# Layer-norm statistics through the aggregate instruction, with the transposed activations evacuated by the Scalar engine and the routing schedule shifted

A Trainium2 kernel in raw Bass, reviewed for correctness before it was run.

## The reference

~~~python
import numpy as np
import jax
import jax.numpy as jnp
def _softmax(x, axis=-1):
    return jax.nn.softmax(x, axis=axis)
def _gelu(x):
    return jax.nn.gelu(x, approximate=True)
def _silu(x):
    return jax.nn.silu(x)
def _sigmoid(x):
    return jax.nn.sigmoid(x)
def _layernorm(x, axis=-1, eps=1e-05):
    m = jnp.mean(x, axis=axis, keepdims=True)
    v = jnp.var(x, axis=axis, keepdims=True)
    return (x - m) / jnp.sqrt(v + eps)
def _scatter_add(tgt, idx, src, axis=0):
    return tgt.at[idx].add(src)
def _segment_sum(src, seg, n):
    return jax.ops.segment_sum(src, seg, n)
kernel_name = 'mk_macaron_d1_jaxref_r8_ceed17'
def setup_inputs(seed: int=0):
    np.random.seed(seed)
    _w = jnp.asarray
    def _L0_attn_setup():
        import jax, jax.numpy as jnp
        import numpy as np
        D_MODEL = 128
        N_HEADS = 32
        HEAD_DIM = D_MODEL // N_HEADS
        EPS = 1e-05
        key = jax.random.key(seed)
        ks = jax.random.split(key, 6)
        B, S = (2, 256)
        scale = 1.0 / np.sqrt(D_MODEL)
        return {'x': jax.random.normal(ks[0], (B, S, D_MODEL), dtype=jnp.float32), 'Wqkv_w': jax.random.normal(ks[1], (3 * D_MODEL, D_MODEL), dtype=jnp.float32) * scale, 'Wqkv_b': jax.random.normal(ks[2], (3 * D_MODEL,), dtype=jnp.float32) * 0.01, 'gn_w': jnp.ones((D_MODEL,), dtype=jnp.float32), 'gn_b': jnp.zeros((D_MODEL,), dtype=jnp.float32), 'out_w': jax.random.normal(ks[3], (D_MODEL, D_MODEL), dtype=jnp.float32) * scale, 'out_b': jax.random.normal(ks[4], (D_MODEL,), dtype=jnp.float32) * 0.01}
    _L0_attn_in = _L0_attn_setup()
    def _L0_ffn_setup():
        import jax, jax.numpy as jnp
        import numpy as np
        B, S, D = (1, 256, 128)
        E, F = (16, 128)
        NG, TKG, K = (4, 2, 4)
        NSH = 2
        SCALE = 2.5
        STD = 0.02
        EPG = E // NG
        def _route(x_flat, router_w, bias):
            logits = x_flat.astype(jnp.float32) @ router_w.T
            scores = jax.nn.sigmoid(logits)
            s = scores + bias[None, :]
            sg = s.reshape(-1, NG, EPG)
            group_score = jax.lax.top_k(sg, 2)[0].sum(-1)
            gidx = jax.lax.top_k(group_score, TKG)[1]
            gmask = jnp.sum(jax.nn.one_hot(gidx, NG, dtype=jnp.float32), axis=1) > 0
            emask = jnp.repeat(gmask, EPG, axis=1)
            masked = jnp.where(emask, s, -1.0)
            topk_idx = jax.lax.top_k(masked, K)[1]
            tw = jnp.take_along_axis(scores, topk_idx, axis=1)
            tw = tw / (tw.sum(-1, keepdims=True) + 1e-20)
            tw = tw * SCALE
            return (topk_idx, tw)
        key = jax.random.key(seed)
        ks = jax.random.split(key, 8)
        return {'hidden_states': jax.random.normal(ks[0], (B, S, D), jnp.float32), 'router_w': jax.random.normal(ks[1], (E, D), jnp.float32) * STD, 'bias': jnp.zeros((E,), jnp.float32), 'gate_w': jax.random.normal(ks[2], (E, D, F), jnp.float32) * STD, 'up_w': jax.random.normal(ks[3], (E, D, F), jnp.float32) * STD, 'down_w': jax.random.normal(ks[4], (E, F, D), jnp.float32) * STD, 'sh_gate_w': jax.random.normal(ks[5], (D, NSH * F), jnp.float32) * STD, 'sh_up_w': jax.random.normal(ks[6], (D, NSH * F), jnp.float32) * STD, 'sh_down_w': jax.random.normal(ks[7], (NSH * F, D), jnp.float32) * STD}
    _L0_ffn_in = _L0_ffn_setup()
    _d = {'L0_attn_x': _L0_attn_in['x'], 'L0_attn_Wqkv_w': _L0_attn_in['Wqkv_w'], 'L0_attn_Wqkv_b': _L0_attn_in['Wqkv_b'], 'L0_attn_gn_w': _L0_attn_in['gn_w'], 'L0_attn_gn_b': _L0_attn_in['gn_b'], 'L0_attn_out_w': _L0_attn_in['out_w'], 'L0_attn_out_b': _L0_attn_in['out_b'], 'L0_ffn_router_w': _L0_ffn_in['router_w'], 'L0_ffn_bias': _L0_ffn_in['bias'], 'L0_ffn_gate_w': _L0_ffn_in['gate_w'], 'L0_ffn_up_w': _L0_ffn_in['up_w'], 'L0_ffn_down_w': _L0_ffn_in['down_w'], 'L0_ffn_sh_gate_w': _L0_ffn_in['sh_gate_w'], 'L0_ffn_sh_up_w': _L0_ffn_in['sh_up_w'], 'L0_ffn_sh_down_w': _L0_ffn_in['sh_down_w']}
    _x0 = _d['L0_attn_x']
    _d['L0_attn_x'] = jax.random.normal(jax.random.fold_in(jax.random.key(seed), 1), (4, 1024, 128), dtype=_x0.dtype)
    del _x0
    return _d
def reference(L0_attn_x, L0_attn_Wqkv_w, L0_attn_Wqkv_b, L0_attn_gn_w, L0_attn_gn_b, L0_attn_out_w, L0_attn_out_b, L0_ffn_router_w, L0_ffn_bias, L0_ffn_gate_w, L0_ffn_up_w, L0_ffn_down_w, L0_ffn_sh_gate_w, L0_ffn_sh_up_w, L0_ffn_sh_down_w):
    def _L0_attn_ref(x, Wqkv_w, Wqkv_b, gn_w, gn_b, out_w, out_b):
        import jax, jax.numpy as jnp
        import numpy as np
        D_MODEL = 128
        N_HEADS = 32
        HEAD_DIM = D_MODEL // N_HEADS
        EPS = 1e-05
        B, S, Dm = x.shape
        H, Dh = (N_HEADS, HEAD_DIM)
        qkv = x @ Wqkv_w.T + Wqkv_b
        qkv = qkv.reshape(B, S, 3, H, Dh)
        q, k, v = (qkv[:, :, 0], qkv[:, :, 1], qkv[:, :, 2])
        a = jnp.einsum('bthd,bshd->bhts', q, k)
        ctx = jnp.einsum('bhts,bshd->bthd', a, v)
        g = ctx.transpose(0, 2, 3, 1)
        mean = g.mean(axis=(2, 3), keepdims=True)
        var = ((g - mean) ** 2).mean(axis=(2, 3), keepdims=True)
        gh = (g - mean) * jax.lax.rsqrt(var + EPS)
        gh = gh * gn_w.reshape(H, Dh, 1) + gn_b.reshape(H, Dh, 1)
        ctx = gh.transpose(0, 3, 1, 2).reshape(B, S, Dm)
        return ctx @ out_w.T + out_b
    def _L0_ffn_ref(hidden_states, router_w, bias, gate_w, up_w, down_w, sh_gate_w, sh_up_w, sh_down_w):
        import jax, jax.numpy as jnp
        import numpy as np
        B, S, D = (1, 256, 128)
        E, F = (16, 128)
        NG, TKG, K = (4, 2, 4)
        NSH = 2
        SCALE = 2.5
        STD = 0.02
        EPG = E // NG
        def _route(x_flat, router_w, bias):
            logits = x_flat.astype(jnp.float32) @ router_w.T
            scores = jax.nn.sigmoid(logits)
            s = scores + bias[None, :]
            sg = s.reshape(-1, NG, EPG)
            group_score = jax.lax.top_k(sg, 2)[0].sum(-1)
            gidx = jax.lax.top_k(group_score, TKG)[1]
            gmask = jnp.sum(jax.nn.one_hot(gidx, NG, dtype=jnp.float32), axis=1) > 0
            emask = jnp.repeat(gmask, EPG, axis=1)
            masked = jnp.where(emask, s, -1.0)
            topk_idx = jax.lax.top_k(masked, K)[1]
            tw = jnp.take_along_axis(scores, topk_idx, axis=1)
            tw = tw / (tw.sum(-1, keepdims=True) + 1e-20)
            tw = tw * SCALE
            return (topk_idx, tw)
        x = hidden_states.reshape(-1, D)
        topk_idx, tw = _route(x, router_w, bias)
        combine = (jax.nn.one_hot(topk_idx, E, dtype=tw.dtype) * tw[..., None]).sum(1)
        h = jnp.einsum('td,edf->etf', x, gate_w)
        u = jnp.einsum('td,edf->etf', x, up_w)
        y = jnp.einsum('etf,efd->etd', jax.nn.silu(h) * u, down_w)
        routed = jnp.einsum('etd,te->td', y, combine)
        sh = jax.nn.silu(x @ sh_gate_w) * (x @ sh_up_w) @ sh_down_w
        return (routed + sh).reshape(hidden_states.shape)
    x = L0_attn_x
    x = x + 0.5 * _L0_ffn_ref(_layernorm(x, axis=-1), L0_ffn_router_w, L0_ffn_bias, L0_ffn_gate_w, L0_ffn_up_w, L0_ffn_down_w, L0_ffn_sh_gate_w, L0_ffn_sh_up_w, L0_ffn_sh_down_w)
    x = x + _L0_attn_ref(_layernorm(x, axis=-1), L0_attn_Wqkv_w, L0_attn_Wqkv_b, L0_attn_gn_w, L0_attn_gn_b, L0_attn_out_w, L0_attn_out_b)
    x = x + 0.5 * _L0_ffn_ref(_layernorm(x, axis=-1), L0_ffn_router_w, L0_ffn_bias, L0_ffn_gate_w, L0_ffn_up_w, L0_ffn_down_w, L0_ffn_sh_gate_w, L0_ffn_sh_up_w, L0_ffn_sh_down_w)
    return x
_drawn_inputs = setup_inputs
def setup_inputs(seed=0):
    import zlib
    import numpy as np
    out = dict(_drawn_inputs(seed))
    spreads = {'L0_attn_gn_w': (1.0, 0.2), 'L0_attn_gn_b': (0.0, 0.1), 'L0_ffn_bias': (0.0, 0.8)}
    factors = {'L0_attn_Wqkv_b': 8.0,
     'L0_attn_out_b': 7.93,
     'L0_ffn_router_w': 8.0,
     'L0_ffn_gate_w': 8.0,
     'L0_ffn_up_w': 8.0,
     'L0_ffn_down_w': 8.0,
     'L0_ffn_sh_gate_w': 8.0,
     'L0_ffn_sh_up_w': 8.0,
     'L0_ffn_sh_down_w': 8.0}
    for name, (base, spread) in spreads.items():
        noise = np.random.default_rng([zlib.crc32(name.encode()), seed]).standard_normal(out[name].shape)
        drawn = base * np.exp(spread * noise) if base else spread * noise
        out[name] = jnp.asarray(drawn.astype(out[name].dtype))
    for name, factor in factors.items():
        out[name] = (out[name] * factor).astype(out[name].dtype)
    return out
~~~

## The kernel before

This version passed the check below.

Parts that the change does not touch are left out, as marked.

~~~python
from contextlib import ExitStack
import concourse.bass as bass
from concourse import mybir
F32 = mybir.dt.float32
F32R = mybir.dt.float32r
U32 = mybir.dt.uint32
ALU = mybir.AluOpType
ACT = mybir.ActivationFunctionType
AX = mybir.AxisListType
P = 128
HEAD = 4
EPS = 1e-5
GROUPS, PER_GROUP = 4, 4
TOP_GROUPS, TOP_K = 2, 4
ROUTED_SCALE = 2.5
SHARED = 2
BLOCK = 512
TILES = BLOCK // P
NEAR_ZERO = 2.0 ** -24
def macaron_kernel(nc, x, Wqkv_w, Wqkv_b, gn_w, gn_b, out_w, out_b, router_w, bias,
                   gate_w, up_w, down_w, sh_gate_w, sh_up_w, sh_down_w, out):
    BATCH, SEQ, D = x.shape
    E = router_w.shape[0]
    UNITS = SHARED + E
    PAIR = 2 * UNITS
    BT = SEQ // P
    NBLK = BATCH * SEQ // BLOCK
    STEPS = 2 * NBLK
    PAIRS = STEPS // 2
    LAST = PAIRS - 1
    ATT0, ATT1 = 2, BATCH + 2
    LAG = 4
    TS = 2
    SLOTS = 4
    ESEM = 4
    CSEM = 2
    AHEAD = 10
    ROUTE_OPS = 27
    CONSTS = 12
    IDENT_AT = 4
    ATT_OPS = 20
# ... lines 42 to 45 left out
    with ctx:
        def sb(name, shape, dt=F32):
            return ctx.enter_context(nc.sbuf_tensor(name, shape, dt))
        def pb(name):
            return ctx.enter_context(nc.psum_tensor(name, [P, 512], F32))
        def sem(name):
            return ctx.enter_context(nc.semaphore(name))
        X = sb("X", [P, BATCH * BT, P])
        W_in = sb("W_in", [P, UNITS, 3, P])
        W_hi = sb("W_hi", [P, UNITS, 3, P], F32R)
        W_lo = sb("W_lo", [P, UNITS, 3, P], F32R)
        XT = sb("XT", [P, BLOCK])
        XT_hi = sb("XT_hi", [P, 2, BLOCK], F32R)
        XT_lo = sb("XT_lo", [P, 2, BLOCK], F32R)
        S = sb("S", [P, 2, BLOCK])
        T = sb("T", [P, TS, BLOCK])
        A = sb("A", [P, SLOTS, BLOCK])
        A_hi = sb("A_hi", [P, SLOTS, BLOCK], F32R)
        A_lo = sb("A_lo", [P, SLOTS, BLOCK], F32R)
        CB = sb("CB", [P, E, BLOCK])
        YT = sb("YT", [P, BLOCK])
        bst = sb("bst", [P, TILES, 6])
        parts = sb("parts", [P, 5, TILES])
        nmean = sb("nmean", [P, TILES])
        vareps = sb("vareps", [P, TILES])
        rstd = sb("rstd", [P, TILES])
        shift = sb("shift", [P, TILES])
        XN = sb("XN", [P, TILES, P])
        lg = sb("lg", [P, TILES, E])
        near = sb("near", [P, TILES, E])
        sil = sb("sil", [P, TILES, E])
        rcl = sb("rcl", [P, TILES, E])
        score = sb("score", [P, TILES, E])
        sel = sb("sel", [P, TILES, E])
        hi2 = sb("hi2", [P, TILES * GROUPS, 2])
# ... lines 81 to 99 left out
        CT = sb("CT", [E * TILES, P])
# ... lines 101 to 109 left out
        RT = sb("RT", [P, E])
# ... lines 111 to 129 left out
        XA = sb("XA", [P, BT, P + 1])
        XAT = sb("XAT", [P, BT, P])
        GS = sb("GS", [P, P + 1])
# ... lines 133 to 140 left out
        AT = sb("AT", [P, P + 1])
# ... lines 142 to 160 left out
        yP = pb("yP")
        prepP = pb("prepP")
        backP = pb("backP")
        attP = pb("attP")
        combT = nc.dram_tensor("combT", [STEPS, E, BLOCK], F32, kind="Internal").ap()
        x_first, x_rest = sem("x_first"), sem("x_rest")
        w_in = [sem(f"w_in{i}") for i in range(1 + E // ESEM)]
        router_in, small_in = sem("router_in"), sem("small_in")
        const_seq = sem("const_seq")
        w_hi_done, w_lo_done, w_lo_late = sem("w_hi_done"), sem("w_lo_done"), sem("w_lo_late")
        setup_psum, setup_sb = sem("setup_psum"), sem("setup_sb")
        gate_done, up_done, down_done = sem("gate_done"), sem("up_done"), sem("down_done")
        silu_done, mul_done = sem("silu_done"), sem("mul_done")
        gate_weighted = sem("gate_weighted")
        high_done, low_done = sem("high_done"), sem("low_done")
        y_copied, y_back, x_updated = sem("y_copied"), sem("y_back"), sem("x_updated")
        stats_seq, rstd_ready, xn_ready = sem("stats_seq"), sem("rstd_ready"), sem("xn_ready")
        xt_done, xt_hi_ready, xt_lo_ready = sem("xt_done"), sem("xt_hi_ready"), sem("xt_lo_ready")
        xt_ready = sem("xt_ready")
        logits_done, silu_route, route_seq = sem("logits_done"), sem("silu_route"), sem("route_seq")
        norm_seq = sem("norm_seq")
        z_ready, row_added = sem("z_ready"), sem("row_added")
        ct_done, ct_ready, ct_stored = sem("ct_done"), sem("ct_ready"), sem("ct_stored")
        cb_in = [sem(f"cb_in{i}") for i in range(E // CSEM)]
        stored = sem("stored")
        att_seq = sem("att_seq")
        att_pow = sem("att_pow")
        att_pe = sem("att_pe")
        att_act = sem("att_act")
        xa_ready = sem("xa_ready")
        attended = sem("attended")
        block = ctx.enter_context(nc.Block())
        def gate_left(step, w):
# ... lines 194 to 252 left out
        @block.gpsimd
        def _(pool):
            def split_low(unit):
                pool.wait_ge(w_hi_done, unit + 1)
                pool.tensor_tensor(W_lo[:, unit, :, :], W_in[:, unit, :, :],
                                   W_hi[:, unit, :, :].bitcast(F32),
                                   ALU.subtract).then_inc(w_lo_done, 1)
            def split_activations(n, slot):
                pool.wait_ge(high_done, n + 1)
                pool.tensor_tensor(A_lo[:, slot, :], A[:, slot, :], A_hi[:, slot, :].bitcast(F32),
                                   ALU.subtract).then_inc(low_done, 1)
            def step_rstd(t):
                pool.wait_ge(stats_seq, 4 * (t + 1))
                pool.tensor_tensor(rstd[:, :], vareps[:, :], half[:, 0:TILES],
                                   ALU.pow).then_inc(rstd_ready, 1)
                pool.wait_ge(rstd_ready, 2 * t + 1)
                pool.tensor_tensor(shift[:, :], nmean[:, :], rstd[:, :], ALU.mult).then_inc(rstd_ready, 1)
            def next_low(t, q):
                pool.wait_ge(xt_hi_ready, t + 1)
                pool.tensor_tensor(XT_lo[:, q, :], XT[:, :], XT_hi[:, q, :].bitcast(F32),
                                   ALU.subtract).then_inc(xt_lo_ready, 1)
            pool.memset(ident[:, :], 0.0).then_inc(const_seq, 1)
            pool.memset(half[:, :], -0.5).then_inc(const_seq, 1)
            pool.memset(ones[:, :], 1.0).then_inc(const_seq, 1)
            pool.wait_ge(const_seq, 3)
            pool.affine_select(out=ident[:, :], in_=ident[:, :], compare_op=ALU.not_equal, fill=1.0,
                               base=0, pattern=[[-1, P]], channel_multiplier=1).then_inc(const_seq, 1)
            step_rstd(0)
            pool.memset(before[:, :, :, :], 1.0).then_inc(const_seq, 1)
            pool.memset(XA[:, :, :], 1.0).then_inc(const_seq, 1)
            pool.memset(blk1[:, :], 1.0).then_inc(const_seq, 1)
# ... lines 284 to 295 left out
            pool.affine_select(out=heads, in_=heads, compare_op=ALU.is_ge, fill=0.0, base=HEAD - 1,
                               pattern=[[HEAD, P // HEAD], [0, HEAD]],
                               channel_multiplier=-1).then_inc(const_seq, 1)
            def pair(p, first, attention, last):
                n = PAIR * p
                for u in range(PAIR):
                    w, s = u % UNITS, u // UNITS
                    early = first and s == 0
                    if early and w == 1:
                        step_rstd(1)
                    if w == 13 and not last:
                        step_rstd(2 * p + s + 2)
                    if w == (7 if early else 1) and not (last and s == 1):
                        next_low(2 * p + s + 1, (s + 1) % 2)
                    if attention and u == 3:
                        pool.wait_ge(att_seq, ATT_OPS * (p - ATT0) + 4)
                        pool.tensor_tensor(arstd[:, :], avar[:, :], half[:, :],
                                           ALU.pow).then_inc(att_pow, 1)
                        pool.wait_ge(att_pow, 3 * (p - ATT0) + 1)
                        pool.tensor_tensor(ashift[:, :], anmean[:, :], arstd[:, :],
                                           ALU.mult).then_inc(att_pow, 1)
                    if attention and u == 27:
                        pool.wait_ge(att_seq, ATT_OPS * (p - ATT0) + 15)
                        pool.tensor_tensor(grstd[:, :], gvar[:, :], half[:, 0:1],
                                           ALU.pow).then_inc(att_pow, 1)
                    if not (first and u == 0):
                        split_activations(n + u - 1, (u - 1) % SLOTS)
            for unit in range(AHEAD):
# ... lines 324 to 334 left out
        def _(pe):
# ... lines 336 to 351 left out
            def transpose_next(t):
# ... lines 353 to 355 left out
                for j in range(TILES):
                    mm = pe.transpose(prepP[:, j * P:(j + 1) * P], XN[:, j, :], ident[:, :])
                mm.then_inc(xt_done, 1)
            def logits(t):
                pe.wait_ge(xt_ready, t + 1)
                for j in range(TILES):
                    mm = pe.matmul(prepP[:, j * E:(j + 1) * E], XT[:, j * P:(j + 1) * P], RT[:, :],
                                   start=True, stop=True)
                mm.then_inc(logits_done, 1)
            def transpose_weights(t):
                pe.wait_ge(route_seq, ROUTE_OPS * (t + 1))
                pe.transpose(prepP[:, 0:P], comb[:, :], ident[:, :]).then_inc(ct_done, 1)
            def attention_stage(u, b):
                v = ATT_OPS * b
# ... lines 370 to 423 left out
            def pair(p, first, attention, last, after=False):
                n, t0 = PAIR * p, 2 * p
                for u in range(PAIR + (LAG if last else 0)):
                    w, s = u % UNITS, u // UNITS
                    if u < PAIR:
# ... lines 429 to 433 left out
                        if w == 0:
                            pe.wait_ge(xt_lo_ready, t0 + s + 1)
                        left = gate_left(t0 + (u - 2) // UNITS, (u - 2) % UNITS)
                        for i, (dst, done, left) in enumerate(((gateP[u % 2], gate_done, left),
                                                               (upP[u % 2], up_done, (mul_done, n + u - 1)))):
                            if not (first and u < 2):
                                pe.wait_ge(*left)
                            product(dst[:, :], W_hi[:, w, i, :], W_lo[:, w, i, :], XT_hi[:, s, :],
                                    XT_lo[:, s, :], True, True).then_inc(done, 1)
                    if not (first and u < LAG):
                        down(n, u - LAG, t0 + (u - LAG) // UNITS)
                    if w == 6 and not (first and s == 0):
                        if attention and s == 1:
                            pe.wait_ge(att_act, 6 * (p - ATT0) + 3)
                        if s == 0 and after:
                            pe.wait_ge(attended, 2 * (p - ATT0 + 1))
                        transpose_back(t0 + s - 1)
                    if first and u == 1:
                        transpose_weights(0)
                    if first and u == 6:
                        pe.wait_ge(small_in, 16 * 10)
                        for i, matrix in enumerate((Wk_in, Wv_in, Wo_in)):
                            mm = pe.transpose(attP[:, i * P:(i + 1) * P], matrix[:, :], ident[:, :])
                        mm.then_inc(setup_psum, 1)
                    early = first and s == 0
                    if early and w == 5:
                        transpose_next(1)
                    if not (last and s >= 1):
                        if w == (7 if early else 1):
                            logits(t0 + s + 1)
                        if w == (16 if early else 11):
                            transpose_weights(t0 + s + 1)
                    if w == 17 and not last:
                        transpose_next(t0 + s + 2)
                    if attention:
                        attention_stage(u, p - ATT0)
            pe.wait_ge(const_seq, IDENT_AT)
            pe.wait_ge(router_in, 32)
            pe.transpose(attP[:, 3 * P:3 * P + E], R_in[:, :], ident[0:E, 0:E]).then_inc(setup_psum, 1)
            transpose_next(0)
            pe.wait_ge(setup_sb, 1)
            logits(0)
            pair(0, True, False, False)
# ... lines 477 to 484 left out
        @block.scalar
        def _(act):
            def split_high(unit):
                if unit == 0:
                    act.wait_ge(w_in[0], 48)
                if unit >= SHARED and (unit - SHARED) % ESEM == 0:
                    act.wait_ge(w_in[1 + (unit - SHARED) // ESEM], 48)
                act.copy(W_hi[:, unit, :, :], W_in[:, unit, :, :]).then_inc(w_hi_done, 1)
            def copy_y(t):
                act.wait_ge(down_done, UNITS * (t + 1))
                act.copy(YT[:, :], yP[:, :]).then_inc(y_copied, 1)
            def normalise(t, blk, part):
                act.wait_ge(rstd_ready, 2 * (t + 1))
                for j in range(part * TILES // 2, (part + 1) * TILES // 2):
                    ins = act.activation(XN[:, j, :], X[:, bass.ds(blk * TILES + j, 1), :]
                                         .rearrange("p o d -> p (o d)"), ACT.Identity,
                                         scale=rstd[:, j:j + 1], bias=shift[:, j:j + 1])
                ins.then_inc(xn_ready, 1)
            def next_high(t, q):
                act.wait_ge(xt_ready, t + 1)
                act.copy(XT_hi[:, q, :], XT[:, :]).then_inc(xt_hi_ready, 1)
            def route_silu(t):
                act.wait_ge(route_seq, ROUTE_OPS * t + 3)
                act.activation(sil[:, :, :], lg[:, :, :], ACT.Silu).then_inc(silu_route, 1)
            def copy_weights(t):
                act.wait_ge(ct_done, t + 1)
                if not (isinstance(t, int) and t == 0):
                    act.wait_ge(ct_stored, 16 * t)
                act.copy(CT[:, :], prepP[0:E * TILES, 0:P]).then_inc(ct_ready, 1)
            def attention_stage(u, b):
                if 4 <= u < 8:
                    if u == 4:
                        act.wait_ge(att_pow, 3 * b + 2)
                    for j in range(2 * (u - 4), 2 * (u - 3)):
                        ins = act.activation(XA[:, j, 0:P], X[:, bass.ds(b * BT + j, 1), :]
                                             .rearrange("p o d -> p (o d)"), ACT.Identity,
                                             scale=arstd[:, j:j + 1], bias=ashift[:, j:j + 1])
                    if u == 7:
                        ins.then_inc(xa_ready, 1)
                if u == 10:
                    act.wait_ge(att_pe, 12 * b + 1)
                    act.copy(GS[:, :], attP[:, 0:P + 1]).then_inc(att_act, 1)
                if u in (10, 13):
                    g = (u - 10) // 3
                    act.wait_ge(att_pe, 12 * b + 2 + g)
                    act.copy(XAT[:, g * TILES:(g + 1) * TILES, :], backP[:, :]).then_inc(att_act, 1)
                if u == 19:
                    act.wait_ge(att_pe, 12 * b + 6)
                    act.copy(AT[:, :], attP[:, 0:P + 1]).then_inc(att_act, 1)
                    act.copy(Am[:, :], attP[:, 2 * P:3 * P]).then_inc(att_act, 1)
                if u == 32:
                    act.wait_ge(att_pe, 12 * b + 10)
                    act.copy(Bm[:, :], attP[:, 0:P]).then_inc(att_act, 1)
            def pair(p, first, attention, last):
                n, t0 = PAIR * p, 2 * p
                for u in range(PAIR + (LAG + 1 if last else 0)):
# ... lines 541 to 543 left out
                    if u < PAIR:
                        act.wait_ge(gate_done, n + u + 1)
                        if w < SHARED:
                            if not (first and u < 2):
                                act.wait_ge(mul_done, n + u - 1)
                            dst = S[:, u % 2, :]
                        else:
                            dst = gateP[u % 2][:, :]
                        act.activation(dst, gateP[u % 2][:, :], ACT.Silu).then_inc(silu_done, 1)
                    if first and u == 1:
                        copy_weights(0)
                    if first and u == 7:
                        act.wait_ge(setup_psum, 2)
                        for i, matrix in enumerate((WkT, WvT, WoT)):
                            act.copy(matrix[:, :], attP[:, i * P:(i + 1) * P]).then_inc(setup_sb, 1)
                    if first and u + AHEAD < UNITS:
                        split_high(u + AHEAD)
                    if u <= PAIR and not (first and u == 0):
                        v = u - 1
                        act.wait_ge(mul_done, n + v + 1)
                        if not (first and v < SLOTS):
                            act.wait_ge(down_done, n + v + 1 - SLOTS)
                        act.copy(A_hi[:, v % SLOTS, :], A[:, v % SLOTS, :]).then_inc(high_done, 1)
                    early = first and s == 0
                    if early and w in (2, 3):
                        normalise(1, 1, w - 2)
                    if not (last and s >= 1):
                        if w == (6 if early else 0):
                            next_high(t0 + s + 1, (s + 1) % 2)
                        if w == (9 if early else 3):
                            route_silu(t0 + s + 1)
                        if w == (17 if early else 12):
                            copy_weights(t0 + s + 1)
                    if w in (14, 16) and not last:
                        normalise(t0 + s + 2, 2 * ((p + 1) % BATCH) + s, w // 2 - 7)
                    if attention:
                        attention_stage(u, p - ATT0)
            act.wait_ge(const_seq, 2)
            act.activation(warm[:, :], half[:, 0:1], ACT.Silu)
            act.wait_ge(setup_psum, 1)
            act.copy(RT[:, :], attP[:, 3 * P:3 * P + E]).then_inc(setup_sb, 1)
            normalise(0, 0, 0)
            normalise(0, 0, 1)
            next_high(0, 0)
# ... lines 588 to 601 left out
        def _(dve):
            def merge_stats(seq, base, halves, nmean_out, var_out, tmp):
                dve.wait_ge(seq, base + 1)
                dve.tensor_tensor(tmp[:, 0, :], halves[:, :, 1], halves[:, :, 4], ALU.add)
                dve.tensor_tensor(tmp[:, 1, :], halves[:, :, 1], halves[:, :, 4], ALU.subtract)
                dve.tensor_tensor(tmp[:, 2, :], halves[:, :, 2], halves[:, :, 5], ALU.add).then_inc(seq, 1)
                dve.wait_ge(seq, base + 2)
                dve.tensor_scalar(nmean_out, tmp[:, 0, :], -0.5, None, ALU.mult)
                dve.scalar_tensor_tensor(tmp[:, 3, :], tmp[:, 1, :], 0.25, tmp[:, 1, :], ALU.mult, ALU.mult)
                dve.tensor_scalar(tmp[:, 4, :], tmp[:, 2, :], 1.0 / P, EPS, ALU.mult,
                                  ALU.add).then_inc(seq, 1)
                dve.wait_ge(seq, base + 3)
                dve.tensor_tensor(var_out, tmp[:, 3, :], tmp[:, 4, :], ALU.add).then_inc(seq, 1)
            def split_low(unit):
                dve.wait_ge(w_hi_done, unit + 1)
                dve.tensor_tensor(W_lo[:, unit, :, :], W_in[:, unit, :, :],
                                  W_hi[:, unit, :, :].bitcast(F32), ALU.subtract).then_inc(w_lo_late, 1)
            def stats(t, blk):
                for j in range(TILES):
                    ins = dve.bn_stats(bst[:, j, :], X[:, bass.ds(blk * TILES + j, 1), :]
                                       .rearrange("p o d -> p (o d)"))
                ins.then_inc(stats_seq, 1)
                merge_stats(stats_seq, 4 * t, bst, nmean[:, :], vareps[:, :], parts)
            def next_full(t):
                dve.wait_ge(xt_done, t + 1)
                if not (isinstance(t, int) and t == 0):
                    dve.wait_ge(xt_lo_ready, t)
                dve.tensor_copy(XT[:, :], prepP[:, :]).then_inc(xt_ready, 1)
            G16 = TILES * GROUPS
            comb_v = comb[:, 0:E * TILES].rearrange("p (e j) -> p j e", j=TILES)
            def route(t, part):
                base = ROUTE_OPS * t
                sel4 = sel[:, :, :].rearrange("p t (g i) -> p (t g) i", i=PER_GROUP)
                if part == 0:
                    dve.wait_ge(logits_done, t + 1)
                    flat = prepP[:, 0:TILES * E]
                    near_f = near[:, :, :].rearrange("p t e -> p (t e)")
                    dve.tensor_scalar(near_f, flat, -NEAR_ZERO, None, ALU.is_gt).then_inc(route_seq, 1)
                    dve.wait_ge(route_seq, base + 1)
                    dve.scalar_tensor_tensor(near_f, flat, NEAR_ZERO, near_f, ALU.is_lt,
                                             ALU.mult).then_inc(route_seq, 1)
                    dve.wait_ge(route_seq, base + 2)
                    dve.scalar_tensor_tensor(lg[:, :, :].rearrange("p t e -> p (t e)"), near_f, NEAR_ZERO,
                                             flat, ALU.mult, ALU.add).then_inc(route_seq, 1)
                    dve.wait_ge(route_seq, base + 3)
                    dve.reciprocal(rcl[:, :, :], lg[:, :, :]).then_inc(route_seq, 1)
                if part == 1:
# ... lines 649 to 653 left out
                    dve.tensor_tensor(sel[:, :, :], score[:, :, :], ebias[:, :, :],
                                      ALU.add).then_inc(route_seq, 1)
                    dve.wait_ge(route_seq, base + 6)
                    dve.tensor_tensor(hi2[:, :, :], sel4[:, :, 0:2], sel4[:, :, 2:4],
# ... lines 658 to 660 left out
                if part == 2:
# ... lines 662 to 668 left out
                    dve.tensor_tensor(gsc[:, :, :].rearrange("p t g -> p (t g)"), top1[:, :], mid[:, :],
                                      ALU.add).then_inc(route_seq, 1)
                if part == 3:
                    dve.wait_ge(route_seq, base + 13)
# ... lines 673 to 680 left out
                    dve.tensor_tensor(gt[:, :, :, :], gt[:, :, :, :], eq[:, :, :, :],
                                      ALU.add).then_inc(route_seq, 1)
                    dve.wait_ge(route_seq, base + 17)
                    dve.tensor_reduce(grank[:, :], gt[:, :, :, :].rearrange("p t g h -> p (t g) h"),
                                      AX.X, ALU.add).then_inc(route_seq, 1)
                if part == 4:
                    dve.wait_ge(route_seq, base + 18)
# ... lines 688 to 694 left out
                    dve.wait_ge(route_seq, base + 20)
                    dve.scalar_tensor_tensor(mk, gm, -1.0, pk, ALU.add, ALU.add).then_inc(route_seq, 1)
                if part == 5:
                    for j in range(TILES):
                        ins = dve.max(top8[:, j, :], masked[:, j, :])
                    ins.then_inc(route_seq, 1)
                if part == 6:
                    for j in range(TILES):
                        ins = dve.max_index(idx8[:, j, :], top8[:, j, :], masked[:, j, :])
                    ins.then_inc(route_seq, 1)
                    dve.wait_ge(route_seq, base + 23)
                    places = idx8[:, :, 0:TOP_K].unsqueeze(2).broadcast_to([P, TILES, E, TOP_K])
                    dve.tensor_tensor(hot[:, :, :, :], enum[:, :, :, :], places,
                                      ALU.is_equal).then_inc(route_seq, 1)
                if part == 7:
                    dve.wait_ge(route_seq, base + 24)
                    dve.tensor_reduce(emask[:, :, :], hot[:, :, :, :], AX.X, ALU.add).then_inc(route_seq, 1)
                    dve.wait_ge(route_seq, base + 25)
                    dve.tensor_tensor(wsel[:, :, :], emask[:, :, :], score[:, :, :],
                                      ALU.mult).then_inc(route_seq, 1)
                    dve.wait_ge(route_seq, base + 26)
                    dve.tensor_reduce(wsum[:, :], wsel[:, :, :], AX.X, ALU.add).then_inc(norm_seq, 1)
                    dve.wait_ge(norm_seq, 3 * t + 1)
                    dve.tensor_scalar(wsum[:, :], wsum[:, :], 1e-20, None, ALU.add).then_inc(norm_seq, 1)
                    dve.wait_ge(norm_seq, 3 * t + 2)
                    dve.reciprocal(wrec[:, :], wsum[:, :]).then_inc(norm_seq, 1)
# ... lines 721 to 724 left out
            def residual(t, blk):
                dve.wait_ge(y_back, t + 1)
                xb = X[:, bass.ds(blk * TILES, TILES), :].rearrange("p j d -> p (j d)")
                dve.scalar_tensor_tensor(xb, backP[:, :], 0.5, xb, ALU.mult,
                                         ALU.add).then_inc(x_updated, 1)
            def attention_stage(u, b):
                v = ATT_OPS * b
                if u < 3:
# ... lines 733 to 737 left out
                    if u == 2:
                        ins.then_inc(att_seq, 1)
                        merge_stats(att_seq, v, ast, anmean[:, :], avar[:, :], aparts)
                if u == 11:
# ... lines 742 to 745 left out
                    dve.tensor_scalar(nmu[:, :], GS[:, P:P + 1], -1.0 / SEQ / SEQ, None, ALU.mult)
                    dve.tensor_scalar(Gn[:, :], GS[:, 0:P], 1.0 / SEQ, None, ALU.mult).then_inc(att_seq, 1)
                if u == 14:
                    dve.wait_ge(att_pe, 12 * b + 4)
# ... lines 750 to 752 left out
                    dve.scalar_tensor_tensor(rv[:, :], bvb[:, :], float(SEQ), attP[:, P:2 * P],
                                             ALU.mult, ALU.add).then_inc(att_seq, 1)
                    dve.scalar_tensor_tensor(Gc[:, 0:P], attP[:, 2 * P:3 * P], nmu[:, :], Gn[:, :],
                                             ALU.mult, ALU.add).then_inc(att_seq, 1)
                if u == 17:
                    dve.wait_ge(att_pe, 12 * b + 5)
                    dve.scalar_tensor_tensor(Mf[:, :], rv[:, :], bk[:, :], attP[:, 0:P],
                                             ALU.mult, ALU.add).then_inc(att_seq, 1)
                    dve.wait_ge(att_seq, v + 9)
                    dve.tensor_tensor(Mm[:, :], Mf[:, :], blk1[:, :], ALU.mult).then_inc(att_seq, 1)
                if u == 21:
# ... lines 764 to 766 left out
                    dve.tensor_tensor(chmean[:, :], attP[:, P:P + 1], AT[:, P:P + 1],
                                      ALU.add).then_inc(att_seq, 1)
                if u == 24:
                    dve.wait_ge(att_seq, v + 12)
# ... lines 771 to 776 left out
                    dve.scalar_tensor_tensor(dev2[:, :], dev[:, :], dev[:, :], chvar[:, :],
                                             ALU.mult, ALU.add).then_inc(att_seq, 1)
                if u == 27:
                    dve.wait_ge(att_pe, 12 * b + 9)
                    dve.tensor_scalar(gvar[:, :], attP[:, 3 * P:3 * P + 1], EPS, None,
                                      ALU.add).then_inc(att_seq, 1)
                if u == 29:
                    dve.wait_ge(att_pow, 3 * b + 3)
                    dve.tensor_tensor(gsc1[:, :], grstd[:, :], gw[:, :], ALU.mult).then_inc(att_seq, 1)
                    dve.wait_ge(att_seq, v + 16)
                    dve.tensor_tensor(gms[:, :], gmean[:, :], gsc1[:, :], ALU.mult)
                    dve.tensor_scalar(ATs[:, :], AT[:, 0:P], gsc1[:, :], None, ALU.mult).then_inc(att_seq, 1)
                    dve.wait_ge(att_seq, v + 17)
                    dve.tensor_tensor(gsh[:, :], gb[:, :], gms[:, :], ALU.subtract).then_inc(att_seq, 1)
                    dve.wait_ge(att_seq, v + 18)
                    dve.scalar_tensor_tensor(z1[:, :], AT[:, P:P + 1], gsc1[:, :], gsh[:, :],
                                             ALU.mult, ALU.add).then_inc(z_ready, 1)
                    dve.wait_ge(z_ready, b + 1)
                    dve.tensor_scalar(zb[:, :], ones[:, :], z1[:, :], None, ALU.mult).then_inc(att_seq, 1)
                if u == 33:
                    dve.wait_ge(att_pe, 12 * b + 10)
                    dve.wait_ge(att_act, 6 * b + 6)
                    dve.tensor_tensor(brow[:, :], attP[:, P:2 * P], bob[:, :], ALU.add).then_inc(att_seq, 1)
                if u == 34:
                    dve.wait_ge(att_seq, v + 20)
                    for g in range(BT // TILES):
                        xb = X[:, bass.ds(b * BT + g * TILES, TILES), :]
                        dve.tensor_tensor(xb, xb, brow[:, :].unsqueeze(1).broadcast_to([P, TILES, P]),
                                          ALU.add).then_inc(row_added, 1)
                if u == 35:
                    for g, bank in enumerate((attP, backP)):
                        xb = X[:, bass.ds(b * BT + g * TILES, TILES), :].rearrange("p j d -> p (j d)")
                        dve.wait_ge(att_pe, 12 * b + 11 + g)
                        dve.wait_ge(row_added, 2 * b + 1 + g)
                        dve.tensor_tensor(xb, bank[:, :], xb, ALU.add).then_inc(attended, 1)
            def weight(t, u, w):
                e = w - SHARED
                if e % CSEM == 0:
                    dve.wait_ge(cb_in[e // CSEM], 16 * (t + 1))
                dve.tensor_tensor(T[:, u % TS, :], gateP[u % 2][:, :], CB[:, e, :],
                                  ALU.mult).then_inc(gate_weighted, 1)
            def pair(p, first, attention, last):
                n, t0 = PAIR * p, 2 * p
                for u in range(PAIR):
                    w, s = u % UNITS, u // UNITS
                    early = first and s == 0
                    if w in ((13, 14) if early else (7, 8)) and not (last and s == 1):
                        dve.wait_ge(route_seq, ROUTE_OPS * (t0 + s + 1) + (21 if w in (7, 13) else 22))
                    dve.wait_ge(silu_done, n + u + 1)
                    if w < SHARED:
                        gated = S[:, u % 2, :]
                    else:
                        weight(t0 + s, u, w)
                        gated = T[:, u % TS, :]
                        dve.wait_ge(gate_weighted, E * (t0 + s) + w - SHARED + 1)
                    dve.wait_ge(up_done, n + u + 1)
                    if not (first and u < SLOTS):
                        dve.wait_ge(low_done, n + u + 1 - SLOTS)
                    dve.tensor_tensor(A[:, u % SLOTS, :], upP[u % 2][:, :], gated,
                                      ALU.mult).then_inc(mul_done, 1)
                    if w == 7 and not (first and s == 0):
                        residual(t0 + s - 1, 2 * ((p - 1 + s) % BATCH) + (1 - s))
                    if early and w == 0:
                        dve.wait_ge(x_rest, 16 * BATCH)
                        stats(1, 1)
                    if not (last and s == 1):
                        at = 6 if early else 0
                        if w == at:
                            next_full(t0 + s + 1)
                        if at + 2 <= w < at + 10:
                            route(t0 + s + 1, w - at - 2)
                    if w == 12 and not last:
                        dve.wait_ge(mul_done, n + u + 1)
                        stats(t0 + s + 2, 2 * ((p + 1) % BATCH) + s)
                    if first and u + AHEAD < UNITS:
                        split_low(u + AHEAD)
                    if attention:
                        attention_stage(u, p - ATT0)
            dve.memset(comb[:, :], 0.0)
            dve.wait_ge(x_first, 16)
            stats(0, 0)
            next_full(0)
            dve.wait_ge(router_in, 32)
            dve.wait_ge(const_seq, CONSTS)
            dve.wait_ge(xt_hi_ready, 1)
            dve.tensor_tensor(XT_lo[:, 0, :], XT[:, :], XT_hi[:, 0, :].bitcast(F32),
                              ALU.subtract).then_inc(xt_lo_ready, 1)
            dve.tensor_scalar(blkm[:, :], blk1[:, :], 1.0 / HEAD, None, ALU.mult).then_inc(attended, 2)
            for part in range(8):
                if part in (5, 6):
                    dve.wait_ge(route_seq, 21 if part == 5 else 22)
                route(0, part)
            pair(0, True, False, False)
            for p in range(1, ATT0):
                pair(p, False, False, False)
            with dve.Fori(ATT0, ATT1) as p:
                pair(p, False, True, False)
# ... lines 874 to 877 left out
_INS = ["L0_attn_x", "L0_attn_Wqkv_w", "L0_attn_Wqkv_b", "L0_attn_gn_w", "L0_attn_gn_b",
        "L0_attn_out_w", "L0_attn_out_b", "L0_ffn_router_w", "L0_ffn_bias", "L0_ffn_gate_w",
        "L0_ffn_up_w", "L0_ffn_down_w", "L0_ffn_sh_gate_w", "L0_ffn_sh_up_w", "L0_ffn_sh_down_w"]
_OUTS = [((4, 1024, 128), "float32")]
def kernel(**inputs):
# ... lines 883 to 888 left out
    for name in _INS:
        a = _np.ascontiguousarray(inputs[name])
        arrays[f"in_{name}_dram"] = a
        args.append(nc.dram_tensor(f"in_{name}_dram", a.shape, _mybir.dt.from_np(a.dtype), kind="ExternalInput").ap())
    for i, (shape, dtype) in enumerate(_OUTS):
        dt = _mybir.dt.from_np(_np.dtype(dtype))
        args.append(nc.dram_tensor(f"out_{i}_dram", shape, dt, kind="ExternalOutput").ap())
# ... lines 896 to 900 left out
~~~

## The change

The change takes work off the Vector engine in the pipelined MoE/attention loop. Per-step mean and variance now come from `bn_aggr` into a small `mv` tile, and GpSimd adds EPS and negates the mean before its power and multiply. The Scalar engine reads the transposed block straight from PSUM twice, once rounded into `XT_hi` and once in full into `XT`, so the separate `xt_hi_ready` handshake goes away. The logits, routing and weight-transpose stages move one unit later in steady state, and `bn_stats` moves one unit earlier so that its result is ready for the aggregation.

~~~diff
--- before.py
+++ after.py
@@ -64,9 +64,9 @@
         A_lo = sb("A_lo", [P, SLOTS, BLOCK], F32R)
         CB = sb("CB", [P, E, BLOCK])
         YT = sb("YT", [P, BLOCK])
         bst = sb("bst", [P, TILES, 6])
-        parts = sb("parts", [P, 5, TILES])
+        mv = sb("mv", [P, TILES, 2])
         nmean = sb("nmean", [P, TILES])
         vareps = sb("vareps", [P, TILES])
         rstd = sb("rstd", [P, TILES])
         shift = sb("shift", [P, TILES])
@@ -174,9 +174,9 @@
         gate_weighted = sem("gate_weighted")
         high_done, low_done = sem("high_done"), sem("low_done")
         y_copied, y_back, x_updated = sem("y_copied"), sem("y_back"), sem("x_updated")
         stats_seq, rstd_ready, xn_ready = sem("stats_seq"), sem("rstd_ready"), sem("xn_ready")
-        xt_done, xt_hi_ready, xt_lo_ready = sem("xt_done"), sem("xt_hi_ready"), sem("xt_lo_ready")
+        xt_done, xt_lo_ready = sem("xt_done"), sem("xt_lo_ready")
         xt_ready = sem("xt_ready")
         logits_done, silu_route, route_seq = sem("logits_done"), sem("silu_route"), sem("route_seq")
         norm_seq = sem("norm_seq")
         z_ready, row_added = sem("z_ready"), sem("row_added")
@@ -261,15 +261,18 @@
                 pool.wait_ge(high_done, n + 1)
                 pool.tensor_tensor(A_lo[:, slot, :], A[:, slot, :], A_hi[:, slot, :].bitcast(F32),
                                    ALU.subtract).then_inc(low_done, 1)
             def step_rstd(t):
-                pool.wait_ge(stats_seq, 4 * (t + 1))
+                pool.wait_ge(stats_seq, 2 * (t + 1))
+                pool.tensor_scalar(vareps[:, :], mv[:, :, 1], EPS, None, ALU.add).then_inc(rstd_ready, 1)
+                pool.tensor_scalar(nmean[:, :], mv[:, :, 0], -1.0, None, ALU.mult).then_inc(rstd_ready, 1)
+                pool.wait_ge(rstd_ready, 4 * t + 2)
                 pool.tensor_tensor(rstd[:, :], vareps[:, :], half[:, 0:TILES],
                                    ALU.pow).then_inc(rstd_ready, 1)
-                pool.wait_ge(rstd_ready, 2 * t + 1)
+                pool.wait_ge(rstd_ready, 4 * t + 3)
                 pool.tensor_tensor(shift[:, :], nmean[:, :], rstd[:, :], ALU.mult).then_inc(rstd_ready, 1)
             def next_low(t, q):
-                pool.wait_ge(xt_hi_ready, t + 1)
+                pool.wait_ge(xt_ready, t + 1)
                 pool.tensor_tensor(XT_lo[:, q, :], XT[:, :], XT_hi[:, q, :].bitcast(F32),
                                    ALU.subtract).then_inc(xt_lo_ready, 1)
             pool.memset(ident[:, :], 0.0).then_inc(const_seq, 1)
             pool.memset(half[:, :], -0.5).then_inc(const_seq, 1)
@@ -304,9 +307,9 @@
                     if early and w == 1:
                         step_rstd(1)
                     if w == 13 and not last:
                         step_rstd(2 * p + s + 2)
-                    if w == (7 if early else 1) and not (last and s == 1):
+                    if w == (7 if early else 2) and not (last and s == 1):
                         next_low(2 * p + s + 1, (s + 1) % 2)
                     if attention and u == 3:
                         pool.wait_ge(att_seq, ATT_OPS * (p - ATT0) + 4)
                         pool.tensor_tensor(arstd[:, :], avar[:, :], half[:, :],
@@ -458,11 +461,11 @@
                     early = first and s == 0
                     if early and w == 5:
                         transpose_next(1)
                     if not (last and s >= 1):
-                        if w == (7 if early else 1):
+                        if w == (7 if early else 2):
                             logits(t0 + s + 1)
-                        if w == (16 if early else 11):
+                        if w == (16 if early else 12):
                             transpose_weights(t0 + s + 1)
                     if w == 17 and not last:
                         transpose_next(t0 + s + 2)
                     if attention:
@@ -493,17 +496,20 @@
             def copy_y(t):
                 act.wait_ge(down_done, UNITS * (t + 1))
                 act.copy(YT[:, :], yP[:, :]).then_inc(y_copied, 1)
             def normalise(t, blk, part):
-                act.wait_ge(rstd_ready, 2 * (t + 1))
+                act.wait_ge(rstd_ready, 4 * (t + 1))
                 for j in range(part * TILES // 2, (part + 1) * TILES // 2):
                     ins = act.activation(XN[:, j, :], X[:, bass.ds(blk * TILES + j, 1), :]
                                          .rearrange("p o d -> p (o d)"), ACT.Identity,
                                          scale=rstd[:, j:j + 1], bias=shift[:, j:j + 1])
                 ins.then_inc(xn_ready, 1)
             def next_high(t, q):
-                act.wait_ge(xt_ready, t + 1)
-                act.copy(XT_hi[:, q, :], XT[:, :]).then_inc(xt_hi_ready, 1)
+                act.wait_ge(xt_done, t + 1)
+                act.copy(XT_hi[:, q, :], prepP[:, :])
+                if not (isinstance(t, int) and t == 0):
+                    act.wait_ge(xt_lo_ready, t)
+                act.copy(XT[:, :], prepP[:, :]).then_inc(xt_ready, 1)
             def route_silu(t):
                 act.wait_ge(route_seq, ROUTE_OPS * t + 3)
                 act.activation(sil[:, :, :], lg[:, :, :], ACT.Silu).then_inc(silu_route, 1)
             def copy_weights(t):
@@ -569,11 +575,11 @@
                         normalise(1, 1, w - 2)
                     if not (last and s >= 1):
                         if w == (6 if early else 0):
                             next_high(t0 + s + 1, (s + 1) % 2)
-                        if w == (9 if early else 3):
+                        if w == (9 if early else 4):
                             route_silu(t0 + s + 1)
-                        if w == (17 if early else 12):
+                        if w == (17 if early else 13):
                             copy_weights(t0 + s + 1)
                     if w in (14, 16) and not last:
                         normalise(t0 + s + 2, 2 * ((p + 1) % BATCH) + s, w // 2 - 7)
                     if attention:
@@ -620,14 +626,12 @@
                 for j in range(TILES):
                     ins = dve.bn_stats(bst[:, j, :], X[:, bass.ds(blk * TILES + j, 1), :]
                                        .rearrange("p o d -> p (o d)"))
                 ins.then_inc(stats_seq, 1)
-                merge_stats(stats_seq, 4 * t, bst, nmean[:, :], vareps[:, :], parts)
-            def next_full(t):
-                dve.wait_ge(xt_done, t + 1)
-                if not (isinstance(t, int) and t == 0):
-                    dve.wait_ge(xt_lo_ready, t)
-                dve.tensor_copy(XT[:, :], prepP[:, :]).then_inc(xt_ready, 1)
+            def whole_stats():
+                for j in range(TILES):
+                    ins = dve.bn_aggr(mv[:, j, :], bst[:, j, :])
+                ins.then_inc(stats_seq, 1)
             G16 = TILES * GROUPS
             comb_v = comb[:, 0:E * TILES].rearrange("p (e j) -> p j e", j=TILES)
             def route(t, part):
                 base = ROUTE_OPS * t
@@ -819,10 +823,12 @@
                 n, t0 = PAIR * p, 2 * p
                 for u in range(PAIR):
                     w, s = u % UNITS, u // UNITS
                     early = first and s == 0
-                    if w in ((13, 14) if early else (7, 8)) and not (last and s == 1):
-                        dve.wait_ge(route_seq, ROUTE_OPS * (t0 + s + 1) + (21 if w in (7, 13) else 22))
+                    if w == 12 and not last:
+                        dve.wait_ge(stats_seq, 2 * (t0 + s + 2) + 1)
+                    if w in ((13, 14) if early else (8, 9)) and not (last and s == 1):
+                        dve.wait_ge(route_seq, ROUTE_OPS * (t0 + s + 1) + (21 if w in (8, 13) else 22))
                     dve.wait_ge(silu_done, n + u + 1)
                     if w < SHARED:
                         gated = S[:, u % 2, :]
                     else:
@@ -838,15 +844,17 @@
                         residual(t0 + s - 1, 2 * ((p - 1 + s) % BATCH) + (1 - s))
                     if early and w == 0:
                         dve.wait_ge(x_rest, 16 * BATCH)
                         stats(1, 1)
+                        dve.wait_ge(stats_seq, 3)
+                        whole_stats()
                     if not (last and s == 1):
-                        at = 6 if early else 0
-                        if w == at:
-                            next_full(t0 + s + 1)
-                        if at + 2 <= w < at + 10:
-                            route(t0 + s + 1, w - at - 2)
+                        at = 8 if early else 3
+                        if at <= w < at + 8:
+                            route(t0 + s + 1, w - at)
                     if w == 12 and not last:
+                        whole_stats()
+                    if w == 11 and not last:
                         dve.wait_ge(mul_done, n + u + 1)
                         stats(t0 + s + 2, 2 * ((p + 1) % BATCH) + s)
                     if first and u + AHEAD < UNITS:
                         split_low(u + AHEAD)
@@ -854,12 +862,13 @@
                         attention_stage(u, p - ATT0)
             dve.memset(comb[:, :], 0.0)
             dve.wait_ge(x_first, 16)
             stats(0, 0)
-            next_full(0)
+            dve.wait_ge(stats_seq, 1)
+            whole_stats()
             dve.wait_ge(router_in, 32)
             dve.wait_ge(const_seq, CONSTS)
-            dve.wait_ge(xt_hi_ready, 1)
+            dve.wait_ge(xt_ready, 1)
             dve.tensor_tensor(XT_lo[:, 0, :], XT[:, :], XT_hi[:, 0, :].bitcast(F32),
                               ALU.subtract).then_inc(xt_lo_ready, 1)
             dve.tensor_scalar(blkm[:, :], blk1[:, :], 1.0 / HEAD, None, ALU.mult).then_inc(attended, 2)
             for part in range(8):
~~~

## The check

The check is the build for the chip, then a run in the instruction-level simulator with its race detector on. The run must end, and the outputs must be finite and agree with the reference within bounds. The ways it can end:

A. it passes
B. a data race: two accesses to the same memory (SBUF, PSUM or DRAM) that nothing orders, a PSUM bank conflict among them
C. a semaphore race: a wait that different increments can meet, or an increment or clear that is not ordered with a wait and can change what the wait sees
D. deadlock or hang: instructions wait on each other for ever, whether the build finds the cycle, the simulator stops, or the run times out
E. NaN or inf turns up in an output or on the way
F. wrong values: finite, but they differ from the reference by more than the check allows
G. a read of memory that was never written or still holds another tile's data, or an access out of bounds
H. the build refuses the kernel: no space, an operand or instruction that the hardware rules do not allow, or a check of the builder such as low-precision accumulation
I. the chip stops the program with an error

## The review, before the run

**Statistics counts.** `stats` and `whole_stats` each increment `stats_seq` once, so a step contributes 2.
- Step 0 reaches 2. Step 1, at early w=0, goes 3, wait 3, then 4.
- In pair 0, s=0, w=11 gives 5. The w=12 wait `2 * (t0 + s + 2) + 1` is 5, the aggregate gives 6, and `step_rstd(2)` waits for 6. At s=1 the same wait is 7.
- The `not last` guards match on producer and consumer.

**`bst`.** The RAW into `bn_aggr` is covered by that wait. The next overwrite, at w=11 one step later, follows `dve.wait_ge(mul_done, n + u + 1)`, which a later Vector instruction raises. Safe.

**`mv`.** The Vector engine writes it and GpSimd reads it at w=13. The next write is at w=12 one step on, after `low_done` waits that GpSimd raises well past `step_rstd`. For the write of step 1, the wait on `xt_ready` 1 depends through the transpose and `normalise` on `rstd_ready` 4, so both reads are over. Safe.

**`rstd_ready`.** There are four increments per step, all from GpSimd. The waits are 4t+2 (both inputs), 4t+3 (`rstd`), and 4(t+1) in `normalise`. `nmean` and `vareps` are now private to GpSimd, and reuse is ordered through `stats_seq`. The attention path keeps `merge_stats` with its own `aparts`.

**`XT`, `XT_hi`, `XT_lo`.** This area deserves the least trust, because `XT_hi` is written before the `xt_lo_ready` wait.
- For step t the slot t%2 was last read by the products of step t-2. `transpose_next(t)` sits at w=17 of step t-2, after those products, so `xt_done` t+1 closes that read.
- The low-part read of the same slot was closed when `next_high(t-1)` waited for `xt_lo_ready` t-1.
- `XT` itself is overwritten only after `xt_lo_ready` t, and after `logits(t-1)`, which precedes `transpose_next(t)` on PE.
- `xt_ready` is on the second copy. Scalar is an in-order engine, so it covers both copies for GpSimd, PE and the initial Vector subtract.
- The first `xt_lo_ready` increment comes from Vector and later ones from GpSimd. GpSimd's first needs `xt_ready` 2, which needs `xt_lo_ready` 1, so no wait can be met by the wrong engine.

**`prepP` bank.** The order is transposes, two Scalar reads, logits (`xt_ready`), Vector reads (`logits_done`), weight transpose (all 27 `route_seq`), then Scalar copy. `transpose_next` keeps its unchanged guard in lines not shown. No two engines meet in the bank.

**Schedule and deadlock.**
- Steady: Scalar evacuates at w=0, logits and low part at w=2, route parts at w=3..10, SiLU at w=4, weight transpose at w=12, copy at w=13. Each consumer needs only earlier units, or earlier work in its own unit.
- At w=4 the Scalar engine needs from the Vector engine only work through w=3 before SiLU, so route part 1 waiting on it closes no cycle.
- Early: transpose at 5, evacuate at 6, logits at 7, parts at 8..15, transpose at 16, copy at 17.
- The waits for 21 and 22 sit at w=8,9 (early 13,14), which are parts 5 and 6.
- In an attention pair, PE at u=30 needs Vector u=28, which its products there already require through `mul_done`.
- Startup has no cycle: `step_rstd(0)` needs only `x_first` data and the constants already waited for.

**Attention and X.** Stats at w=11 read batch (p+1)%4 while attention works on p-2, a different batch. Batch 0 is attended in pair 2 and read again in pair 3.

**Numerics and legality.** `bn_aggr` yields mean and variance, so `-mean` and `var + EPS` match the old formulas up to rounding. A routing flip at a near tie is possible but improbable. GpSimd touches only SBUF. `XT_hi` receives the same fp32 values, rounded to F32R by a Scalar copy as before. A leftover use of `xt_hi_ready` or `parts` in unseen lines would break the build, but nothing suggests one.

Chances: A 88%, B 4%, C 1%, D 2%, E 0.5%, F 2%, G 0.5%, H 1.5%, I 0.5%.

Forecast: A

## The result

The version passed the check.

## An earlier try

An earlier version of this change was refused by the build:

~~~text
ValueError: I-300: Engine Pool is invalid for TensorScalarPtr instruction. Must be DVE. A scalar_tensor_tensor runs only on the Vector engine (DVE), and the compiler refuses the program. Use nc.vector.scalar_tensor_tensor
  line 904, in kernel: macaron_kernel(nc, *args)
  line 252, in macaron_kernel: @block.gpsimd
  line 282, in _: step_rstd(0)
  line 270, in step_rstd: pool.scalar_tensor_tensor(shift[:, :], mv[:, :, 0], -1.0, rstd[:, :],
~~~

From that version to this one:

~~~diff
--- before.py
+++ after.py
@@ -60,18 +60,19 @@
         S = sb("S", [P, 2, BLOCK])
         T = sb("T", [P, TS, BLOCK])
         A = sb("A", [P, SLOTS, BLOCK])
         A_hi = sb("A_hi", [P, SLOTS, BLOCK], F32R)
         A_lo = sb("A_lo", [P, SLOTS, BLOCK], F32R)
         CB = sb("CB", [P, E, BLOCK])
         YT = sb("YT", [P, BLOCK])
         bst = sb("bst", [P, TILES, 6])
         mv = sb("mv", [P, TILES, 2])
+        nmean = sb("nmean", [P, TILES])
         vareps = sb("vareps", [P, TILES])
         rstd = sb("rstd", [P, TILES])
         shift = sb("shift", [P, TILES])
         XN = sb("XN", [P, TILES, P])
         lg = sb("lg", [P, TILES, E])
         near = sb("near", [P, TILES, E])
         sil = sb("sil", [P, TILES, E])
         rcl = sb("rcl", [P, TILES, E])
         score = sb("score", [P, TILES, E])
@@ -257,24 +258,24 @@
                                    W_hi[:, unit, :, :].bitcast(F32),
                                    ALU.subtract).then_inc(w_lo_done, 1)
             def split_activations(n, slot):
                 pool.wait_ge(high_done, n + 1)
                 pool.tensor_tensor(A_lo[:, slot, :], A[:, slot, :], A_hi[:, slot, :].bitcast(F32),
                                    ALU.subtract).then_inc(low_done, 1)
             def step_rstd(t):
                 pool.wait_ge(stats_seq, 2 * (t + 1))
                 pool.tensor_scalar(vareps[:, :], mv[:, :, 1], EPS, None, ALU.add).then_inc(rstd_ready, 1)
-                pool.wait_ge(rstd_ready, 3 * t + 1)
+                pool.tensor_scalar(nmean[:, :], mv[:, :, 0], -1.0, None, ALU.mult).then_inc(rstd_ready, 1)
+                pool.wait_ge(rstd_ready, 4 * t + 2)
                 pool.tensor_tensor(rstd[:, :], vareps[:, :], half[:, 0:TILES],
                                    ALU.pow).then_inc(rstd_ready, 1)
-                pool.wait_ge(rstd_ready, 3 * t + 2)
-                pool.scalar_tensor_tensor(shift[:, :], mv[:, :, 0], -1.0, rstd[:, :],
-                                          ALU.mult, ALU.mult).then_inc(rstd_ready, 1)
+                pool.wait_ge(rstd_ready, 4 * t + 3)
+                pool.tensor_tensor(shift[:, :], nmean[:, :], rstd[:, :], ALU.mult).then_inc(rstd_ready, 1)
             def next_low(t, q):
                 pool.wait_ge(xt_ready, t + 1)
                 pool.tensor_tensor(XT_lo[:, q, :], XT[:, :], XT_hi[:, q, :].bitcast(F32),
                                    ALU.subtract).then_inc(xt_lo_ready, 1)
             pool.memset(ident[:, :], 0.0).then_inc(const_seq, 1)
             pool.memset(half[:, :], -0.5).then_inc(const_seq, 1)
             pool.memset(ones[:, :], 1.0).then_inc(const_seq, 1)
             pool.wait_ge(const_seq, 3)
             pool.affine_select(out=ident[:, :], in_=ident[:, :], compare_op=ALU.not_equal, fill=1.0,
@@ -490,19 +491,19 @@
                 if unit == 0:
                     act.wait_ge(w_in[0], 48)
                 if unit >= SHARED and (unit - SHARED) % ESEM == 0:
                     act.wait_ge(w_in[1 + (unit - SHARED) // ESEM], 48)
                 act.copy(W_hi[:, unit, :, :], W_in[:, unit, :, :]).then_inc(w_hi_done, 1)
             def copy_y(t):
                 act.wait_ge(down_done, UNITS * (t + 1))
                 act.copy(YT[:, :], yP[:, :]).then_inc(y_copied, 1)
             def normalise(t, blk, part):
-                act.wait_ge(rstd_ready, 3 * (t + 1))
+                act.wait_ge(rstd_ready, 4 * (t + 1))
                 for j in range(part * TILES // 2, (part + 1) * TILES // 2):
                     ins = act.activation(XN[:, j, :], X[:, bass.ds(blk * TILES + j, 1), :]
                                          .rearrange("p o d -> p (o d)"), ACT.Identity,
                                          scale=rstd[:, j:j + 1], bias=shift[:, j:j + 1])
                 ins.then_inc(xn_ready, 1)
             def next_high(t, q):
                 act.wait_ge(xt_done, t + 1)
                 act.copy(XT_hi[:, q, :], prepP[:, :])
                 if not (isinstance(t, int) and t == 0):
~~~

## Why

The version was built and ran to the end with the race detector on, and its values agreed. What follows is read from the printed lines. None of the slips named was run, except the earlier try.

**Two Scalar reads of one bank.** `next_high` reads `prepP` twice, and only the second copy carries `.then_inc(xt_ready, 1)`. Both copies are on one in-order engine, and the race detector accepted `xt_ready` t+1 for both. `logits(t)`, which overwrites the start of `prepP`, waits for it, as do `next_low` and the startup subtract. With the increment on the first copy, PE could write the bank under the second read and GpSimd could read an old `XT` (not run).

**`XT_hi` written before the `xt_lo_ready` wait.** The slot for step t was last used by the products of step t-2. `transpose_next(t)` stands at `w == 17` of that step, after its products in PE order, and `xt_done` t+1 follows it. The low-part read of that slot (by GpSimd, for step 0 by the Vector engine) was closed one step earlier, when `next_high(t-1)` waited for `xt_lo_ready` t-1. `XT` has one buffer, so its copy comes after `act.wait_ge(xt_lo_ready, t)`. `logits(t-1)` precedes `transpose_next(t)` on PE.

**Counts of `rstd_ready`.** `step_rstd` makes four increments per step. Its waits are 4t+2 for the two inputs and 4t+3 for `rstd`; `normalise` waits for 4(t+1). A stale `2 * (t + 1)` in `normalise` would have been met at step 0 before `rstd` and `shift` were written (not run).

**`bst` and `mv`.** Each step adds two to `stats_seq`. At `w == 12` the Vector engine waits for 2(t0+s+2)+1: the `stats` of `w == 11` have landed before `bn_aggr` reads `bst`. GpSimd waits for 2(t+1) before it reads `mv`. In steady state the next write of `mv` follows `low_done` waits, which GpSimd raises after that `step_rstd`. For step 1, `dve.wait_ge(xt_ready, 1)` leads back through the transposes and `normalise` to `rstd_ready` 4.

**The shifted routing.** In steady state part 4 now runs at w=7, part 5 at w=8 and part 6 at w=9. The waits for 21 and 22 moved with them, to `(8, 9)`, and the selector to `w in (8, 13)`. With the old `(7, 8)`, the Vector engine would wait at the top of w=7 for count 21, which its own part 4 raises later in that unit. It would hang (not run). Around the SiLU, Vector part 0 at w=3 feeds Scalar at w=4, and Vector part 1 at w=4, whose first lines are left out, is taken to wait for it. Scalar's activation for w=4 stands before `route_silu`, and the copy between them waits for the w=3 product and an earlier `down_done`, so these two engines do not wait on each other in a cycle there. Part 7 ends at w=10, ahead of PE at 12 and Scalar at 13.

**Operands on GpSimd.** The earlier try formed `shift` with `pool.scalar_tensor_tensor`, and the build refused it: "Must be DVE". Here a `tensor_scalar` makes `nmean` and a `tensor_tensor` multiplies it by `rstd`. That cost one tile and one increment, and the waits went from 3t to 4t accordingly. The build took `tensor_scalar` with immediates on this engine.

**Numerics.** `bn_aggr` replaces a hand-written merge of the two halves, and EPS is now added after the merge. The values agreed within bounds. How close any routing choice came to a tie is not shown, and neither is any gain in speed. Several guards, such as those at the head of `transpose_next`, stand in lines left out, so their part rests on the passing run.

## On a chip

The pass does not show that, on the chip, the increment on the second Scalar copy also means that the first copy's write to `XT_hi` has landed. The Trainium skill ("PSUM — Partial Sum Buffer") states that the ScalarE queue is strict FIFO, but nothing shown measures this pair of writes. Speed on the chip rests on nothing shown.

## The review in hindsight

The forecast of A was right. The step that decided it was the work on `XT_hi`: the review named the write ahead of the `xt_lo_ready` wait as the least trusted place. It closed that place with PE's program order for the products and with the previous step's wait for the low-part read. The counts of `stats_seq`, worked with real numbers, and of `rstd_ready`, as formulas in t, closed the hand-over of the statistics.

One step is weaker than it reads: "PE at u=30 needs Vector u=28, which its products there already require through `mul_done`". The product of u=28 raises that count before route part 7 runs in the same unit, so `mul_done` does not cover part 7. The run ended, so the conclusion held: the printed lines of part 7 wait only for Vector's own `route_seq` and `norm_seq` counts (its last lines are left out), and Vector has no attention work at u=28.

## What to carry to other kernels

When a copy moves to another engine and a handshake is dropped, list every reader and every next writer of each buffer, and find for each the increment that now stands for it; one increment that stands for two copies must not sit on the first. When a stage moves by one loop unit, move its waits in the same edit, and check that no engine waits for a count that it raises itself later in the unit. When arithmetic moves to GpSimd, check that the engine has the instruction: the build here refused `scalar_tensor_tensor` there and took `tensor_scalar` and `tensor_tensor`.
